# Start-up constant loads and the semaphores every engine waits on for them

A Trainium2 kernel in raw Bass, reviewed for correctness before it was run.

## The reference

~~~python
import numpy as np
import jax
import jax.numpy as jnp
def _softmax(x, axis=-1):
    return jax.nn.softmax(x, axis=axis)
def _gelu(x):
    return jax.nn.gelu(x, approximate=True)
def _silu(x):
    return jax.nn.silu(x)
def _sigmoid(x):
    return jax.nn.sigmoid(x)
def _layernorm(x, axis=-1, eps=1e-05):
    m = jnp.mean(x, axis=axis, keepdims=True)
    v = jnp.var(x, axis=axis, keepdims=True)
    return (x - m) / jnp.sqrt(v + eps)
def _scatter_add(tgt, idx, src, axis=0):
    return tgt.at[idx].add(src)
def _segment_sum(src, seg, n):
    return jax.ops.segment_sum(src, seg, n)
kernel_name = 'mk_adaln_attn_ffn_d1_seqx_r8_2bda4a'
def setup_inputs(seed: int=0):
    np.random.seed(seed)
    _w = jnp.asarray
    def _rec_inputs():
        import jax
        import jax.numpy as jnp
        _rk = jax.random.key(seed)
        x = -0.000125 + 0.9999 * jax.random.normal(jax.random.fold_in(_rk, 1), (64, 32, 512), jnp.float32)
        _lenS = 32 - jax.random.randint(jax.random.fold_in(_rk, 7), (64,), 0, max(1, 32 // 4) + 1, jnp.int32)
        _lenS2 = 32 - jax.random.randint(jax.random.fold_in(_rk, 8), (64,), 0, max(1, 32 // 4) + 1, jnp.int32)
        cond_128 = 0.0061147 + 1.02565 * jax.random.normal(jax.random.fold_in(_rk, 11), (64, 128), jnp.float32)
        fside_S_0 = -0.022604 + 0.987366 * jax.random.normal(jax.random.fold_in(_rk, 12), (32,), jnp.float32)
        return (x, cond_128, fside_S_0)
    x, cond_128, fside_S_0 = _rec_inputs()
    def _L0_cond_setup():
        import jax, jax.numpy as jnp
        import numpy as np
        K = 8
        T = 1.0
        D_EMBD = 128
        IN_C = 32
        OUT_C = 32
        BS = 32
        H = 512
        HID = 128
        key = jax.random.key(seed)
        ks = jax.random.split(key, 10)
        s = lambda fan_in: 1.0 / np.sqrt(fan_in)
        return {'x': jax.random.normal(ks[0], (BS, IN_C, H), dtype=jnp.float32), 'embedding': jax.random.normal(ks[1], (BS, D_EMBD), dtype=jnp.float32), 'W0': jax.random.normal(ks[2], (D_EMBD, HID), dtype=jnp.float32) * s(D_EMBD), 'b0': jnp.zeros((HID,), dtype=jnp.float32), 'W1': jax.random.normal(ks[3], (HID, HID), dtype=jnp.float32) * s(HID), 'b1': jnp.zeros((HID,), dtype=jnp.float32), 'W2': jax.random.normal(ks[4], (HID, K), dtype=jnp.float32) * s(HID), 'b2': jnp.zeros((K,), dtype=jnp.float32), 'weight': jax.random.normal(ks[5], (K, OUT_C, IN_C, 1), dtype=jnp.float32) * s(IN_C), 'bias_k': jax.random.normal(ks[6], (K, OUT_C), dtype=jnp.float32) * 0.1}
    _L0_cond_all = _L0_cond_setup()
    _L0_cond_in = {k: v for k, v in _L0_cond_all.items() if k in ('W0', 'b0', 'W1', 'b1', 'W2', 'b2', 'weight', 'bias_k')}
    del _L0_cond_all
    def _L0_attn_setup():
        import jax, jax.numpy as jnp
        import numpy as np
        Q_DIM = 512
        N_HEADS = 32
        HEAD_DIM = 128
        INNER = N_HEADS * HEAD_DIM
        EPS = 1e-06
        def rms_norm(x, w):
            xf = x.astype(jnp.float32)
            var = jnp.mean(xf * xf, axis=-1, keepdims=True)
            return (w.astype(jnp.float32) * xf * jax.lax.rsqrt(var + EPS)).astype(x.dtype)
        key = jax.random.key(seed)
        ks = jax.random.split(key, 12)
        s = 1.0 / np.sqrt(Q_DIM)
        return {'hidden_states': jax.random.normal(ks[0], (2, 256, Q_DIM), dtype=jnp.float32), 'Wq': jax.random.normal(ks[1], (Q_DIM, INNER), dtype=jnp.float32) * s, 'bq': jnp.zeros((INNER,), dtype=jnp.float32), 'Wk': jax.random.normal(ks[2], (Q_DIM, INNER), dtype=jnp.float32) * s, 'bk': jnp.zeros((INNER,), dtype=jnp.float32), 'Wv': jax.random.normal(ks[3], (Q_DIM, INNER), dtype=jnp.float32) * s, 'bv': jnp.zeros((INNER,), dtype=jnp.float32), 'Wo': jax.random.normal(ks[4], (INNER, Q_DIM), dtype=jnp.float32) * s, 'bo': jnp.zeros((Q_DIM,), dtype=jnp.float32), 'gq': jnp.ones((INNER,), dtype=jnp.float32), 'gk': jnp.ones((INNER,), dtype=jnp.float32)}
    _L0_attn_all = _L0_attn_setup()
    _L0_attn_in = {k: v for k, v in _L0_attn_all.items() if k in ('Wq', 'bq', 'Wk', 'bk', 'Wv', 'bv', 'Wo', 'bo', 'gq', 'gk')}
    del _L0_attn_all
    def _L0_cond2_setup():
        import jax, jax.numpy as jnp
        import numpy as np
        from jax import lax
        N, C_IN, L = (32, 32, 512)
        C_OUT, K, GROUPS = (32, 9, 4)
        C_DIM, PAD, STRIDE = (128, 4, 1)
        key = jax.random.key(seed)
        k1, k2, k3, k4, k5 = jax.random.split(key, 5)
        x = jax.random.normal(k1, (N, C_IN, L), dtype=jnp.float32)
        c = jax.random.normal(k2, (N, C_DIM), dtype=jnp.float32)
        weight = jax.random.normal(k3, (C_OUT, C_IN // GROUPS, K), dtype=jnp.float32)
        c_weight = jax.random.normal(k4, (C_OUT, C_DIM), dtype=jnp.float32)
        bias = jax.random.normal(k5, (C_OUT,), dtype=jnp.float32)
        return {'x': x, 'c': c, 'weight': weight, 'c_weight': c_weight, 'bias': bias}
    _L0_cond2_all = _L0_cond2_setup()
    _L0_cond2_in = {k: v for k, v in _L0_cond2_all.items() if k in ('weight', 'c_weight')}
    del _L0_cond2_all
    def _L0_ffn_setup():
        import jax, jax.numpy as jnp
        import numpy as np
        B, S, K, N = (4, 256, 512, 512)
        QMAX = 127.0
        key = jax.random.key(seed)
        k1, k2, k3, k4 = jax.random.split(key, 4)
        inp = jax.random.normal(k1, (B, S, K), dtype=jnp.float32)
        qweight_t = jax.random.randint(k2, (K, N), -127, 128, dtype=jnp.int8)
        wscale = jax.random.uniform(k3, (N,), dtype=jnp.float32, minval=0.001, maxval=0.02)
        bias = jax.random.normal(k4, (N,), dtype=jnp.float32)
        return {'inp': inp, 'qweight_t': qweight_t, 'wscale': wscale, 'bias': bias}
    _L0_ffn_all = _L0_ffn_setup()
    _L0_ffn_in = {k: v for k, v in _L0_ffn_all.items() if k in ('qweight_t', 'wscale', 'bias')}
    del _L0_ffn_all
    return {'x': x, 'cond_128': cond_128, 'fside_S_0': fside_S_0, 'L0_cond_W0': _L0_cond_in['W0'], 'L0_cond_b0': _L0_cond_in['b0'], 'L0_cond_W1': _L0_cond_in['W1'], 'L0_cond_b1': _L0_cond_in['b1'], 'L0_cond_W2': _L0_cond_in['W2'], 'L0_cond_b2': _L0_cond_in['b2'], 'L0_cond_weight': _L0_cond_in['weight'], 'L0_cond_bias_k': _L0_cond_in['bias_k'], 'L0_attn_Wq': _L0_attn_in['Wq'], 'L0_attn_bq': _L0_attn_in['bq'], 'L0_attn_Wk': _L0_attn_in['Wk'], 'L0_attn_bk': _L0_attn_in['bk'], 'L0_attn_Wv': _L0_attn_in['Wv'], 'L0_attn_bv': _L0_attn_in['bv'], 'L0_attn_Wo': _L0_attn_in['Wo'], 'L0_attn_bo': _L0_attn_in['bo'], 'L0_attn_gq': _L0_attn_in['gq'], 'L0_attn_gk': _L0_attn_in['gk'], 'L0_cond2_weight': _L0_cond2_in['weight'], 'L0_cond2_c_weight': _L0_cond2_in['c_weight'], 'L0_ffn_qweight_t': _L0_ffn_in['qweight_t'], 'L0_ffn_wscale': _L0_ffn_in['wscale'], 'L0_ffn_bias': _L0_ffn_in['bias']}
def reference(x, cond_128, fside_S_0, L0_cond_W0, L0_cond_b0, L0_cond_W1, L0_cond_b1, L0_cond_W2, L0_cond_b2, L0_cond_weight, L0_cond_bias_k, L0_attn_Wq, L0_attn_bq, L0_attn_Wk, L0_attn_bk, L0_attn_Wv, L0_attn_bv, L0_attn_Wo, L0_attn_bo, L0_attn_gq, L0_attn_gk, L0_cond2_weight, L0_cond2_c_weight, L0_ffn_qweight_t, L0_ffn_wscale, L0_ffn_bias):
    import jax
    import jax.numpy as jnp
    def _L0_cond_ref(x, embedding, W0, b0, W1, b1, W2, b2, weight, bias_k):
        import jax, jax.numpy as jnp
        import numpy as np
        K = 8
        T = 1.0
        D_EMBD = 128
        IN_C = 32
        OUT_C = 32
        BS = 32
        H = 512
        HID = 128
        h = jax.nn.gelu(embedding @ W0 + b0, approximate=False)
        h = jax.nn.gelu(h @ W1 + b1, approximate=False)
        att = jax.nn.softmax((h @ W2 + b2) / T, axis=-1)
        agg_w = jnp.einsum('bk,koi->boi', att, weight[..., 0])
        agg_b = att @ bias_k
        out = jnp.einsum('boi,bih->boh', agg_w, x) + agg_b[:, :, None]
        return out
    def _L0_attn_ref(hidden_states, Wq, bq, Wk, bk, Wv, bv, Wo, bo, gq, gk):
        import jax, jax.numpy as jnp
        import numpy as np
        Q_DIM = 512
        N_HEADS = 32
        HEAD_DIM = 128
        INNER = N_HEADS * HEAD_DIM
        EPS = 1e-06
        def rms_norm(x, w):
            xf = x.astype(jnp.float32)
            var = jnp.mean(xf * xf, axis=-1, keepdims=True)
            return (w.astype(jnp.float32) * xf * jax.lax.rsqrt(var + EPS)).astype(x.dtype)
        B, S, _ = hidden_states.shape
        q = hidden_states @ Wq + bq
        k = hidden_states @ Wk + bk
        v = hidden_states @ Wv + bv
        q = rms_norm(q, gq)
        k = rms_norm(k, gk)
        q = q.reshape(B, S, N_HEADS, HEAD_DIM).transpose(0, 2, 1, 3)
        k = k.reshape(B, S, N_HEADS, HEAD_DIM).transpose(0, 2, 1, 3)
        v = v.reshape(B, S, N_HEADS, HEAD_DIM).transpose(0, 2, 1, 3)
        scale = 1.0 / np.sqrt(HEAD_DIM)
        attn = jnp.einsum('bhqd,bhkd->bhqk', q.astype(jnp.float32), k.astype(jnp.float32)) * scale
        attn = jax.nn.softmax(attn, axis=-1)
        out = jnp.einsum('bhqk,bhkd->bhqd', attn, v.astype(jnp.float32))
        out = out.transpose(0, 2, 1, 3).reshape(B, S, INNER).astype(hidden_states.dtype)
        return out @ Wo + bo
    def _L0_cond2_ref(x, c, weight, c_weight, bias):
        import jax, jax.numpy as jnp
        import numpy as np
        from jax import lax
        N, C_IN, L = (32, 32, 512)
        C_OUT, K, GROUPS = (32, 9, 4)
        C_DIM, PAD, STRIDE = (128, 4, 1)
        out = lax.conv_general_dilated(x, weight, window_strides=(STRIDE,), padding=[(PAD, PAD)], dimension_numbers=('NCH', 'OIH', 'NCH'), feature_group_count=GROUPS)
        ctx = jnp.einsum('nd,od->no', c, c_weight)
        out = out + ctx[:, :, None] + bias[None, :, None]
        return out
    def _L0_ffn_ref(inp, qweight_t, wscale, bias):
        import jax, jax.numpy as jnp
        import numpy as np
        B, S, K, N = (4, 256, 512, 512)
        QMAX = 127.0
        Bb, Ss, Kk = inp.shape
        x = inp.reshape(Bb * Ss, Kk)
        amax = jnp.max(jnp.abs(x), axis=1, keepdims=True)
        iscale = amax / QMAX
        q = jnp.clip(jnp.round(x / jnp.maximum(iscale, 1e-12)), -QMAX, QMAX).astype(jnp.int8)
        d = jnp.matmul(q, qweight_t, preferred_element_type=jnp.int32)
        out = d.astype(jnp.float32) * iscale * wscale[None, :] + bias[None, :]
        return out.reshape(Bb, Ss, -1)
    x = x + _L0_attn_ref(_L0_cond_ref(x, cond_128, L0_cond_W0, L0_cond_b0, L0_cond_W1, L0_cond_b1, L0_cond_W2, L0_cond_b2, L0_cond_weight, L0_cond_bias_k), L0_attn_Wq, L0_attn_bq, L0_attn_Wk, L0_attn_bk, L0_attn_Wv, L0_attn_bv, L0_attn_Wo, L0_attn_bo, L0_attn_gq, L0_attn_gk)
    x = x + _L0_ffn_ref(_L0_cond2_ref(x, cond_128, L0_cond2_weight, L0_cond2_c_weight, fside_S_0), L0_ffn_qweight_t, L0_ffn_wscale, L0_ffn_bias)
    return x
_drawn_inputs = setup_inputs
def setup_inputs(seed=0):
    import zlib
    import numpy as np
    out = dict(_drawn_inputs(seed))
    spreads = {'L0_cond_b0': (0.0, 0.629),
     'L0_cond_b1': (0.0, 0.424),
     'L0_cond_b2': (0.0, 0.399),
     'L0_attn_bq': (0.0, 0.348),
     'L0_attn_bk': (0.0, 0.724),
     'L0_attn_bv': (0.0, 0.1),
     'L0_attn_bo': (0.0, 0.1),
     'L0_attn_gq': (1.0, 0.6),
     'L0_attn_gk': (1.0, 0.6)}
    factors = {'L0_ffn_bias': 8.0, 'L0_cond_bias_k': 4.279}
    for name, (base, spread) in spreads.items():
        noise = np.random.default_rng([zlib.crc32(name.encode()), seed]).standard_normal(out[name].shape)
        drawn = base * np.exp(spread * noise) if base else spread * noise
        out[name] = jnp.asarray(drawn.astype(out[name].dtype))
    for name, factor in factors.items():
        out[name] = (out[name] * factor).astype(out[name].dtype)
    return out
~~~

## The kernel before

This version failed with a semaphore race:

~~~text
SemaphoreRace: PE (I-785) waits for semaphore $100 s_cst >= 16, which can be met by SP (I-52) (incremented it to 16) and also by SP (I-53) (incremented it to 32): on hardware the wait may pass after either.
~~~

Parts that the change does not touch are left out, as marked.

~~~python
from contextlib import ExitStack
import numpy as np
import concourse.bass as bass
from concourse import mybir
BATCH, SEQ, DM = 64, 32, 512
ROWS = BATCH * SEQ
P = 128
QUADS = P // SEQ
GROUPS = ROWS // P
HALVES = 2
HG = GROUPS // HALVES
HROWS = HG * P
CHUNK = 512
CHUNKS = HROWS // CHUNK
HEADS, HD = 32, 128
INNER = HEADS * HD
KT = DM // P
PAIRS = HEADS // 2
PIECE = 2 * KT * HD
VN = 4 * HD
NEXP = 8
CD = 128
TAPS, TPAR = 9, 4
TSETS = -(-TAPS // TPAR)
PAD = TAPS // 2
XW = DM + 2 * PAD
EPS = 1e-6
SCALE = float(HD) ** -0.5
QMAX = 127.0
ROUND = 1.5 * 2.0 ** 23
PACK = {}
# ... lines 32 to 38 left out
PACK_COLS = _at
UNITS = PAIRS * HG
PROJ = 4 * HEADS
PIECES = HEADS + 2 * PAIRS
VTILES = HEADS // 4 * HG
def program(nc, x, pack, rowc, wqk, wvo, qw, out):
    f32, f32r, bf16 = mybir.dt.float32, mybir.dt.float32r, mybir.dt.bfloat16
    i8, i32 = mybir.dt.int8, mybir.dt.int32
    ACT = mybir.ActivationFunctionType
    ALU = mybir.AluOpType
    AX = mybir.AxisListType.X
    x1d = nc.dram_tensor("x1_scratch", (ROWS, DM), f32).ap()
    ctx = ExitStack()
    with ctx:
        def sb(name, shape, dt, stack=ctx):
            return stack.enter_context(nc.sbuf_tensor(name, shape, dt))
        def sem(name):
            return ctx.enter_context(nc.semaphore(name))
        cst = sb("cst", [P, PACK_COLS], f32)
        rows = sb("rows", [P, 3, DM], f32)
        ones = sb("ones", [P, P], f32)
# ... lines 60 to 69 left out
        def c_(name):
            return cst[:, PACK[name]]
        attn = ExitStack()
        hTh = sb("hTh", [P, KT, HROWS], f32r, attn)
# ... lines 74 to 81 left out
        woh = [sb(f"woh{i}", [P, PIECE], f32r, attn) for i in range(2)]
        wol = [sb(f"wol{i}", [P, PIECE], f32r, attn) for i in range(2)]
        mean = sb("mean", [P, HG * SEQ + HG], f32, attn)
        rr = sb("rr", [P, HG, SEQ], f32, attn)
        bd = sb("bd", [P, HG, P], f32, attn)
        bdb = sb("bdb", [P, HG, P], f32r, attn)
        bsh = sb("bsh", [P, 2, HG, SEQ], f32, attn)
        onesr = sb("onesr", [P, P], f32r, attn)
        phase = ExitStack()
        acc = sb("acc", [P, 2, HROWS], f32, phase)
        qk = [[sb(f"{n}T{i}", [P, HROWS], f32, phase) for i in range(2)] for n in "qk"]
        sq = [sb(f"sq{i}", [P, CHUNK], f32, phase) for i in range(4)]
        phase.close()
        phase = ExitStack()
        gel1 = sb("gel1", [P, BATCH], f32, phase)
        gel2 = sb("gel2", [P, BATCH], f32, phase)
        gw = sb("gw", [P, BATCH, NEXP], f32, phase)
        phase.close()
        phase = ExitStack()
        vt = sb("vt", [P, HG, VN], f32, phase)
        oh = [sb(f"oh{i}", [P, 2, P], f32r, phase) for i in range(2)]
        ol = [sb(f"ol{i}", [P, 2, P], f32r, phase) for i in range(2)]
        pt = [sb(f"pt{i}", [P, 2, HG, P], f32, phase) for i in range(2)]
        sma = sb("sma", [P, 2 * HG, SEQ], f32, phase)
        smb = sb("smb", [P, 2 * HG, SEQ], f32, phase)
        smx = sb("smx", [P, 2 * HG], f32, phase)
        smr = sb("smr", [P, 2 * HG], f32, phase)
        phase.close()
        attn.close()
        ffn = ExitStack()
        SL = 4
        xim = [sb(f"xim{i}", [P, QUADS, XW], f32, ffn) for i in range(SL)]
        xg = [sb(f"xg{i}", [P, DM], f32, ffn) for i in range(SL)]
        qwi = sb("qwi", [P, KT, DM], i8, ffn)
        qwb = sb("qwb", [P, KT, DM], bf16, ffn)
        ident = sb("ident", [P, P], bf16, ffn)
        yc = [sb(f"yc{i}", [P, DM], f32, ffn) for i in range(2)]
        qf = [sb(f"qf{i}", [P, DM], f32, ffn) for i in range(2)]
        qr = [sb(f"qr{i}", [P, DM], f32, ffn) for i in range(2)]
        qb = [sb(f"qb{i}", [P, DM], bf16, ffn) for i in range(2)]
        qT = [sb(f"qTr{i}", [P, KT, P], bf16, ffn) for i in range(2)]
        st = [sb(f"st{i}", [P, 4], f32, ffn) for i in range(SL)]
        zz = [sb(f"zz{i}", [P, DM], f32, ffn) for i in range(2)]
        zo = [sb(f"zo{i}", [P, DM], f32, ffn) for i in range(SL)]
        ffn.close()
        ps = ctx.enter_context(nc.psum_tensor("ps", [P, 8, 512], f32))
        s_cst = sem("s_cst")
        s_rows = sem("s_rows")
        s_x = sem("s_x")
        s_raw = [sem("s_raw0"), sem("s_raw1")]
        s_cut = sem("s_cut")
        s_split = sem("s_split")
        s_init = sem("s_init")
        s_gs = sem("s_gs")
        s_hc = sem("s_hc")
        s_bv = sem("s_bv")
        s_mlp = sem("s_mlp")
        s_gel = sem("s_gel")
        s_rep = sem("s_rep")
        s_att = sem("s_att")
        s_atx = sem("s_atx")
        s_mp = sem("s_mp")
        s_mp1 = sem("s_mp1")
        s_mix = sem("s_mix")
        s_bd = sem("s_bd")
        s_bsh = sem("s_bsh")
        s_bdb = sem("s_bdb")
        s_ht = sem("s_ht")
        s_hth = sem("s_hth")
        s_htl = sem("s_htl")
        s_proj = sem("s_proj")
        s_pev = sem("s_pev")
        s_acc = sem("s_acc")
        s_sc = sem("s_sc")
        s_sev = sem("s_sev")
        s_tot = sem("s_tot")
        s_mean = sem("s_mean")
        s_sqrt = sem("s_sqrt")
        s_sm = sem("s_sm")
        s_exp = sem("s_exp")
        s_pt = sem("s_pt")
        s_v = sem("s_v")
        s_vev = sem("s_vev")
        s_pv = sem("s_pv")
        s_oh = sem("s_oh")
        s_ol = sem("s_ol")
        s_y = sem("s_y")
        s_ya = sem("s_ya")
        s_x1 = sem("s_x1")
        s_qw = sem("s_qw")
        s_fin = sem("s_fin")
        s_qwb = sem("s_qwb")
        s_xim = [sem(f"s_xim{i}") for i in range(SL)]
# ... lines 175 to 180 left out
        s_qT = sem("s_qT")
        s_d = sem("s_d")
        s_xb = sem("s_xb")
        s_z = sem("s_z")
        s_zo = sem("s_zo")
        s_out = [sem(f"s_out{i}") for i in range(SL)]
        VB, Y0, S0, O0 = (0, 1, 6, 7), 2, 4, 4
        def rnd(t):
            return t.bitcast(f32)
        VLEAD = 9
        YLEAD = VLEAD + 1
        FILL, TURN = YLEAD + 2, 4 * HG
        PT = TURN // HG
        TURNS = UNITS // TURN - 1
        def run_units(eng, step):
            for k in range(FILL):
                step(0, k)
            with eng.Fori(0, TURNS) as i:
                for k in range(FILL, FILL + TURN):
                    step(i, k)
            for k in range(FILL, TURN + YLEAD):
                step(TURNS, k)
        def live(i, k):
            return k >= 0 and not (isinstance(i, int) and TURN * i + k >= UNITS)
        def run_groups(eng, step):
            for k in range(2 * SL - 1):
                step(0, k)
            with eng.Fori(0, GROUPS // SL - 2) as i:
                for k in range(2 * SL - 1, 3 * SL - 1):
                    step(i, k)
            for k in range(2 * SL - 1, 3 * SL - 1):
                step(GROUPS // SL - 2, k)
        def there(i, k):
            return k >= 0 and not (isinstance(i, int) and SL * i + k >= GROUPS)
        def products(c):
            n = 4 * SEQ * NEXP
            return prod[:, (c % 2) * n:(c % 2 + 1) * n].rearrange("p (g m e) -> p g m e", g=4, e=NEXP)
        def mix_products(eng, c):
            wide = [P, 4, SEQ, NEXP]
            return eng.tensor_tensor(
                products(c), c_("mix").rearrange("p (o m e) -> p o m e", o=1, e=NEXP).to_broadcast(wide),
                att[:, 4 * c:4 * c + 4, :].rearrange("p g (o e) -> p g o e", o=1).to_broadcast(wide), ALU.mult)
        block = ctx.enter_context(nc.Block())
        @block.sync
        def _(sp):
            early = PACK["mix"].start
            sp.dma_start(cst[:, 0:early], pack[:, 0:early]).then_inc(s_cst, 16)
            sp.dma_start(cst[:, early:], pack[:, early:]).then_inc(s_cst, 16)
            xr = x.rearrange("(h g p) n -> h p g n", h=HALVES, p=P)
            x1r = x1d.rearrange("(h g p) n -> h p g n", h=HALVES, p=P)
            xo = xin.rearrange("p (g n) -> p g n", g=HG)
            for h in range(HALVES):
                if h:
                    sp.wait_ge(s_pt, h * PAIRS)
                sp.dma_start(xo, xr[h]).then_inc(s_x, 16)
                for s in range(2):
                    if h:
                        sp.wait_ge(s_split, h * PIECES + s - 1)
                    sp.dma_start(raw[s][:], wqk[s]).then_inc(s_raw[s], 16)
                if h:
                    sp.wait_ge(s_ya, h * UNITS)
                    sp.dma_start(x1r[h - 1], yacc[:]).then_inc(s_x1, 16)
                with sp.Fori(1, HEADS // 2) as i:
                    for s in range(2):
                        sp.wait_ge(s_split, 2 * i + (h * PIECES + s - 1))
                        sp.dma_start(raw[s][:], wqk[bass.ds(2 * i + s, 1)].rearrange("a p n -> p (a n)")
                                     ).then_inc(s_raw[s], 16)
                with sp.Fori(0, PAIRS) as i:
                    for s in range(2):
                        sp.wait_ge(s_split, 2 * i + (h * PIECES + HEADS + s - 1))
                        sp.dma_start(raw[s][:], wvo[bass.ds(2 * i + s, 1)].rearrange("a p n -> p (a n)")
                                     ).then_inc(s_raw[s], 16)
            chan = x1d.rearrange("(g q i) n -> g i q n", q=QUADS, i=SEQ)
            rowg = x1d.rearrange("(g p) n -> g p n", p=P)
            outg = out.rearrange("(g p) n -> g p n", p=P)
            def load(g, s):
                for t in range(TPAR):
                    sp.dma_start(xim[s][32 * t:32 * t + 32, :, PAD - t:PAD - t + DM],
                                 chan[bass.ds(g, 1)].rearrange("a i q n -> i (a q) n")).then_inc(s_xim[s], 16)
            def rows_in(g, s):
                sp.dma_start(xg[s][:], rowg[bass.ds(g, 1)].rearrange("a p n -> p (a n)")).then_inc(s_xg[s], 16)
            def result(g, s):
                sp.wait_ge(s_zo, g + 1)
                sp.dma_start(outg[bass.ds(g, 1)].rearrange("a p n -> p (a n)"), zo[s][:]).then_inc(s_out[s], 16)
            sp.wait_ge(s_fin, 1)
            sp.wait_ge(s_x1, 16)
            for c in range(CHUNKS):
                for s in range(c * SL // CHUNKS, (c + 1) * SL // CHUNKS):
                    load(s, s)
                sp.wait_ge(s_ya, HALVES * UNITS - HG + (c + 1) * HG // CHUNKS)
                g = slice(c * HG // CHUNKS, (c + 1) * HG // CHUNKS)
                sp.dma_start(x1r[HALVES - 1][:, g], yacc[:, g]).then_inc(s_x1, 16)
            for s in range(SL):
                rows_in(s, s)
            for s in range(SL):
                sp.wait_ge(s_cv, s + 1)
                load(s + SL, s)
            sp.wait_ge(s_x1, 16 * (HALVES - 1 + CHUNKS))
            with sp.Fori(1, GROUPS // SL - 1) as i:
                for s in range(SL):
                    sp.wait_ge(s_cv, SL * i + s + 1)
                    load(SL * i + s + SL, s)
                    result(SL * i + s - SL, s)
                    rows_in(SL * i + s, s)
            for g in range(GROUPS - SL, GROUPS):
                result(g - SL, g % SL)
                rows_in(g, g % SL)
            for g in range(GROUPS - SL, GROUPS):
                result(g, g % SL)
            for s in range(SL):
                sp.wait_ge(s_out[s], 16 * (GROUPS // SL))
        @block.gpsimd
        def _(pool):
            pool.dma_start(rows[:], rowc).then_inc(s_rows, 16)
            nc.gpsimd.memset(ones[:], 1.0).then_inc(s_init, 1)
            nc.gpsimd.memset(bd[:], 0.0).then_inc(s_init, 1)
            nc.gpsimd.memset(rnd(bdb[:]), 0.0).then_inc(s_init, 1)
            nc.gpsimd.memset(rnd(onesr[:]), 1.0).then_inc(s_init, 1)
            def split(h, k, s, n, used, hi, lo):
                if used:
                    pool.wait_ge(*used)
                pool.wait_ge(s_raw[s], 16 * n)
                nc.gpsimd.tensor_tensor(hi, raw[s][:], ones[:, 0:1].to_broadcast([P, PIECE]), ALU.mult
                                        ).then_inc(s_cut, 1)
                pool.wait_ge(s_cut, h * PIECES + k + 1)
                nc.gpsimd.tensor_tensor(lo, raw[s][:], rnd(hi), ALU.subtract).then_inc(s_split, 1)
            pool.wait_ge(s_cst, 32)
            pool.wait_ge(s_att, 6)
            mix_products(nc.gpsimd, 1).then_inc(s_mp1, 1)
            pool.wait_ge(s_init, 4)
            for h in range(HALVES):
                for s in range(2):
                    split(h, s, s, h * (PIECES // 2) + 1, h and (s_v, h * VTILES), w1h[s], w1l[s])
                with pool.Fori(1, HEADS // 2) as i:
                    for s in range(2):
                        split(h, 2 * i + s, s, h * (PIECES // 2) + i + 1, (s_proj, h * PROJ + 8 * i + 4 * (s - 1)),
                              w1h[s], w1l[s])
                def v_weights(n, slot, m, used):
                    c = slice(m * PIECE, (m + 1) * PIECE)
                    split(h, HEADS + 4 * n + 3 + m, 1 - m, h * (PIECES // 2) + HEADS // 2 + 2 * n + 2 + m, used,
                          wv[slot][:, 0, c], wv[slot][:, 1, c])
                def o_weights(i, s, used):
                    piece = 4 * i + 2 + 3 * s
                    split(h, HEADS + piece, s, h * (PIECES // 2) + HEADS // 2 + 2 * i + 2 + s, used,
                          woh[s][:], wol[s][:])
                for m in range(2):
                    c = slice(m * PIECE, (m + 1) * PIECE)
                    split(h, HEADS + m, m, h * (PIECES // 2) + HEADS // 2 + 1, h and (s_v, h * VTILES),
                          wv[0][:, 0, c], wv[0][:, 1, c])
                o_weights(0, 0, h and (s_y, h * UNITS))
                pool.wait_ge(s_sc, h * HEADS + HEADS)
                pool.wait_ge(s_acc, h * PROJ + PROJ)
                for s in range(2):
                    nc.gpsimd.memset(pt[s][:], 0.0).then_inc(s_ptz, 1)
                for m in range(2):
                    v_weights(0, 1, m, (s_proj, (h + 1) * PROJ))
                o_weights(0, 1, h and (s_y, h * UNITS))
                with pool.Fori(0, HEADS // 8 - 1) as j:
                    for n in range(1, 3):
                        i = 2 * j + n
                        o_weights(i, 0, (s_y, h * UNITS + 2 * HG * i - HG))
                        for m in range(2):
                            v_weights(i, (n + 1) % 2, m, (s_v, h * VTILES + HG * i))
                        o_weights(i, 1, (s_y, h * UNITS + 2 * HG * i))
                for s in range(2):
                    split(h, PIECES - 2 + s, s, (h + 1) * (PIECES // 2),
                          (s_y, h * UNITS + HG * (PAIRS - 3 + s)), woh[s][:], wol[s][:])
            pool.wait_ge(s_v, HALVES * VTILES)
            pool.wait_ge(s_pt, HALVES * PAIRS)
            nc.gpsimd.memset(ident[:], 0.0).then_inc(s_init, 1)
            for s in range(SL):
                nc.gpsimd.memset(xim[s][:, :, 0:PAD], 0.0)
                last = nc.gpsimd.memset(xim[s][:, :, DM:XW], 0.0)
            last.then_inc(s_fin, 1)
            pool.wait_ge(s_init, 5)
            nc.gpsimd.affine_select(out=ident[:], in_=ident[:], compare_op=ALU.not_equal, fill=1.0, base=0,
                                    pattern=[[-1, P]], channel_multiplier=1).then_inc(s_fin, 1)
            with pool.Fori(0, GROUPS // SL) as i:
                for s in range(SL):
                    pool.wait_ge(s_xg[s], 16 * i + 16)
                    nc.gpsimd.tensor_tensor(xg[s][:], xg[s][:], rows[:, 2, :], ALU.add).then_inc(s_xb, 1)
        @block.tensor
        def _(pe):
            mm = nc.tensor.matmul
            pe.wait_ge(s_cst, 16)
            mm(ps[:, 4, 0:BATCH], c_("w0"), c_("cT"), start=True, stop=True).then_inc(s_mlp, 1)
            for q in range(QUADS):
                last = mm(ps[32 * q:32 * q + 32, 7, 0:GROUPS], c_("ccw"),
                          c_("cTq")[:, q * GROUPS:(q + 1) * GROUPS], start=True, stop=True,
                          tile_position=(0, 32 * q))
            last.then_inc(s_mlp, 1)
            pe.wait_ge(s_gel, 1)
            mm(ps[:, 5, 0:BATCH], c_("w1"), gel1[:], start=True, stop=True).then_inc(s_mlp, 1)
            pe.wait_ge(s_rep, 1)
            pe.wait_ge(s_init, 4)
            for q in range(QUADS):
                last = mm(ps[32 * q:32 * q + 32, 6, 0:GROUPS * NEXP], ones[:, 0:32],
                          gw[:].rearrange("p (g q) e -> p q g e", q=QUADS)[:, q], start=True, stop=True,
                          tile_position=(0, 32 * q))
            last.then_inc(s_mlp, 1)
            def proj(h, i, s, first):
                pe.wait_ge(s_split, h * PIECES + i + 1)
                for m in range(4):
                    if not first:
                        pe.wait_ge(s_pev, h * PROJ + 4 * i + m - 3)
                    elif m < 2:
                        pe.wait_ge(s_htl, h * 2 * KT + (m + 1) * KT + 1 - m)
                    c = m % 2
                    for kt in range(KT):
                        w = slice((m // 2) * KT * HD + kt * HD, (m // 2) * KT * HD + (kt + 1) * HD)
                        for j, (a, b) in enumerate(((w1h, hTh), (w1l, hTh), (w1h, hTl))):
                            last = mm(ps[:, m, :], a[s][:, w], b[:, kt, c * CHUNK:(c + 1) * CHUNK],
                                      start=kt == 0 and j == 0, stop=kt == KT - 1 and j == 2)
                    last.then_inc(s_proj, 1)
            def scores(h, i, s, first):
                pe.wait_ge(s_pev, h * PROJ + 4 * i + 4)
                if not first:
                    pe.wait_ge(s_sev, h * HEADS + i - 1)
                for g in range(HG):
                    for q in range(QUADS):
                        r = slice(g * P + 32 * q, g * P + 32 * q + 32)
                        last = mm(ps[32 * q:32 * q + 32, S0 + s, g * SEQ:(g + 1) * SEQ], qk[0][s][:, r],
                                  qk[1][s][:, r], start=True, stop=True, tile_position=(0, 32 * q))
                last.then_inc(s_sc, 1)
            for h in range(HALVES):
                pe.wait_ge(s_x, 16 * h + 16)
                if h:
                    pe.wait_ge(s_vev, h * VTILES)
                def biased(t):
                    if t == 0:
                        pe.wait_ge(s_bdb, h + 1)
# ... lines 412 to 486 left out
                                       h * PIECES + HEADS + 8 * i + 2 * n + 3 + n % 2)
                        pe.wait_ge(s_ol, h * UNITS + TURN * i + u + 1)
                        if u >= 2:
                            pe.wait_ge(s_ya, h * UNITS + TURN * i + u - 1)
                        for hh in range(2):
                            for j, (a, b) in enumerate(((oh, woh), (ol, woh), (oh, wol))):
                                last = mm(ps[:, Y0 + u % 2, :], a[u % 2][:, hh, :],
                                          b[s][:, hh * DM:(hh + 1) * DM], start=hh == 0 and j == 0,
                                          stop=hh == 1 and j == 2)
                        last.then_inc(s_y, 1)
                run_units(pe, step)
            def group(i, k):
                if there(i, k):
                    n = SL * i + k
                    pe.wait_ge(s_xim[k % SL], 64 * i + 64 * (k // SL) + 64)
                    if k >= SL:
                        pe.wait_ge(s_yc, n - 3)
                    for t in range(TSETS):
                        for q in range(QUADS):
                            last = mm(ps[32 * q:32 * q + 32, k % SL, :],
                                      c_("convw")[:, t * SEQ:(t + 1) * SEQ],
                                      xim[k % SL][:, q, t * TPAR:t * TPAR + DM], start=t == 0,
                                      stop=t == TSETS - 1, tile_position=(0, 32 * q))
                    last.then_inc(s_cv, 1)
                v = k - 2
                if there(i, v):
                    pe.wait_ge(s_q, 6 * SL * i + 6 * v + 6)
                    if v >= 2:
                        pe.wait_ge(s_qT, SL * i + v - 1)
                    else:
                        pe.wait_ge(s_fin, 2)
                    for kt in range(KT):
                        last = nc.tensor.transpose(ps[:, 4 + v % 2, 0:256].bitcast(bf16)[:, kt * P:(kt + 1) * P],
                                                   qb[v % 2][:, kt * P:(kt + 1) * P], ident[:])
                    last.then_inc(s_tr, 1)
                w = k - 3
                if there(i, w):
                    pe.wait_ge(s_qT, SL * i + w + 1)
                    if w >= 2:
                        pe.wait_ge(s_z, SL * i + w - 1)
                    elif w == 0:
                        pe.wait_ge(s_qwb, 1)
                    for kt in range(KT):
                        last = mm(ps[:, 6 + w % 2, :], qT[w % 2][:, kt, :], qwb[:, kt, :], start=kt == 0,
                                  stop=kt == KT - 1)
                    last.then_inc(s_d, 1)
            pe.wait_ge(s_ya, HALVES * UNITS)
            pe.wait_ge(s_vev, HALVES * VTILES)
            run_groups(pe, group)
        @block.scalar
        def _(act):
            fn = nc.scalar.activation
            act.wait_ge(s_mlp, 1)
            fn(gel1[:], ps[:, 4, 0:BATCH], ACT.Gelu, bias=c_("b0")).then_inc(s_gel, 1)
            act.wait_ge(s_mlp, 3)
            fn(gel2[:], ps[:, 5, 0:BATCH], ACT.Gelu, bias=c_("b1")).then_inc(s_gel, 1)
            act.wait_ge(s_att, 3)
            fn(att[:], att[:], ACT.Exp).then_inc(s_atx, 1)
            def blocks(h):
                act.wait_ge(s_init, 4)
                if h:
                    act.wait_ge(s_ht, h * 2 * KT)
                for c in range(CHUNKS):
                    act.wait_ge(s_mix, CHUNKS * h + c + 1)
                    for q in range(QUADS):
                        r = slice(32 * q, 32 * q + 32)
                        last = fn(bd[r, 4 * c:4 * c + 4, r], mixT[r, h * HG + 4 * c:h * HG + 4 * c + 4, :], ACT.Copy)
                    last.then_inc(s_bd, 1)
            blocks(0)
            for h in range(HALVES):
                for t in range(2 * KT):
                    act.wait_ge(s_ht, h * 2 * KT + t + 1)
                    fn(hTh[:, t % KT, (t // KT) * CHUNK:(t // KT + 1) * CHUNK], ps[:, VB[t % 4], :], ACT.Copy
                       ).then_inc(s_hth, 1)
                def evac(i, s, j, first):
                    n = 2 * i + s
                    fn(hcur[s][:], hc[:, :, bass.ds(n, 1)].rearrange("p a o -> p (a o)"), ACT.Copy).then_inc(s_hc, 1)
                    act.wait_ge(s_hc, h * HEADS + n + 1)
                    bq, bk, _, g, gb = (hcur[s][:, j:j + 1] for j in range(5))
                    for m in range(4):
                        c = slice((m % 2) * CHUNK, (m % 2 + 1) * CHUNK)
                        act.wait_ge(s_proj, h * PROJ + 4 * n + m + 1)
                        if not first:
                            act.wait_ge(s_acc, h * PROJ + 4 * n + m - 3)
                        fn(sq[m][:], ps[:, m, :], ACT.Square, bias=bq if m < 2 else bk)
                        if j and m == 0:
                            act.wait_ge(s_sc, h * HEADS + n - 1)
                        if m < 2:
                            fn(qk[0][s][:, c], ps[:, m, :], ACT.Identity, bias=gb, scale=g).then_inc(s_pev, 1)
                        else:
                            fn(qk[1][s][:, c], ps[:, m, :], ACT.Identity, bias=bk).then_inc(s_pev, 1)
                act.wait_ge(s_gs, 2)
                evac(0, 0, 0, True)
                evac(0, 1, 0, False)
                with act.Fori(1, HEADS // 2) as i:
                    evac(i, 0, 1, False)
                    evac(i, 1, 1, False)
                act.wait_ge(s_mean, 3 * h + 2)
                fn(mean[:], mean[:], ACT.Sqrt).then_inc(s_sqrt, 1)
                def exps(i, n):
                    act.wait_ge(s_sm, h * 6 * PAIRS + 6 * PT * i + 6 * n + 3)
                    fn(smb[:], sma[:], ACT.Exp).then_inc(s_exp, 1)
                exps(0, 0)
                if h + 1 < HALVES:
                    blocks(h + 1)
                def step(i, k):
                    if k % 2 == 0 and live(i, k - 2):
                        n = (k - 2) // 2
                        act.wait_ge(s_v, h * VTILES + TURN // 2 * i + n + 1)
                        if n >= HG:
                            act.wait_ge(s_pv, h * UNITS + TURN * i + 2 * HG * (n // HG - 1) + HG + n % HG + 1)
                        fn(vt[:, n % HG, :], ps[:, VB[n % 4], :], ACT.Copy).then_inc(s_vev, 1)
                    if live(i, k) and k % HG == 7 and live(i, k + HG):
                        exps(i, k // HG + 1)
                    u = k - VLEAD
                    if live(i, u):
                        s = (u // HG) % 2
                        if u % HG == 0:
                            fn(bvp[s][:], hc[:, 2, bass.ds(2 * PT * i + 2 * (u // HG), 2)], ACT.Copy
                               ).then_inc(s_bv, 1)
                            act.wait_ge(s_bv, h * PAIRS + PT * i + u // HG + 1)
                        act.wait_ge(s_pv, h * UNITS + TURN * i + u + 1)
                        if u >= 2:
                            act.wait_ge(s_y, h * UNITS + TURN * i + u - 1)
                        for hh in range(2):
                            last = fn(oh[u % 2][:, hh, :], ps[:, O0 + u % 2, hh * P:(hh + 1) * P], ACT.Identity,
                                      bias=bvp[s][:, hh:hh + 1])
                        last.then_inc(s_oh, 1)
                run_units(act, step)
            act.wait_ge(s_ya, HALVES * UNITS)
            act.dma_start(qwi[:].rearrange("p k n -> p (k n)").bitcast(i32), qw).then_inc(s_qw, 16)
            def group(i, k):
                if k == 2:
                    act.wait_ge(s_qw, 16)
                    fn(qwb[:], qwi[:], ACT.Copy).then_inc(s_qwb, 1)
                if there(i, k):
                    n = SL * i + k
                    act.wait_ge(s_cst, 32)
                    act.wait_ge(s_cv, n + 1)
                    if k >= 2:
                        act.wait_ge(s_q, 6 * n - 6)
                    fn(yc[k % 2][:], ps[:, k % SL, :], ACT.Identity, bias=convb[:, bass.ds(n, 1)]
                       ).then_inc(s_yc, 1)
                v = k - 2
                if there(i, v):
                    act.wait_ge(s_tr, SL * i + v + 1)
                    if v >= 2:
                        act.wait_ge(s_d, SL * i + v - 1)
                    fn(qT[v % 2][:].rearrange("p k r -> p (k r)"), ps[:, 4 + v % 2, 0:256].bitcast(bf16),
                       ACT.Copy).then_inc(s_qT, 1)
            run_groups(act, group)
        @block.vector
        def _(dve):
            tt, ts, stt = nc.vector.tensor_tensor, nc.vector.tensor_scalar, nc.vector.scalar_tensor_tensor
            red = nc.vector.tensor_reduce
            dve.wait_ge(s_cst, 32)
            nc.vector.tensor_copy(hc[:, 0:3, :].rearrange("p a n -> p (a n)"),
                                  cst[:, PACK["bq"].start:PACK["bv"].stop])
            tt(hc[:, 3, :], c_("gq"), c_("gk"), ALU.mult).then_inc(s_gs, 1)
            dve.wait_ge(s_gs, 1)
            tt(hc[:, 4, :], hc[:, 3, :], c_("bq"), ALU.mult).then_inc(s_gs, 1)
            dve.wait_ge(s_mlp, 2)
            ts(convb[:], ps[:, 7, 0:GROUPS], c_("fside"), None, ALU.add)
            dve.wait_ge(s_gel, 2)
            tt(gw[:], gel2[:].rearrange("p (b o) -> p b o", o=1).to_broadcast([P, BATCH, NEXP]),
               c_("w2").rearrange("p (o e) -> p o e", o=1).to_broadcast([P, BATCH, NEXP]), ALU.mult
               ).then_inc(s_rep, 1)
            a3 = amt[:, 0:GROUPS].rearrange("p (g o) -> p g o", o=1).to_broadcast([P, GROUPS, NEXP])
            r3 = amt[:, GROUPS:].rearrange("p (g o) -> p g o", o=1).to_broadcast([P, GROUPS, NEXP])
            dve.wait_ge(s_mlp, 4)
            tt(att[:], ps[:, 6, 0:GROUPS * NEXP].rearrange("p (g e) -> p g e", e=NEXP),
               c_("b2").rearrange("p (o e) -> p o e", o=1).to_broadcast([P, GROUPS, NEXP]), ALU.add
               ).then_inc(s_att, 1)
            dve.wait_ge(s_att, 1)
            red(amt[:, 0:GROUPS], att[:], AX, ALU.max).then_inc(s_att, 1)
            dve.wait_ge(s_att, 2)
            tt(att[:], att[:], a3, ALU.subtract).then_inc(s_att, 1)
            dve.wait_ge(s_atx, 1)
            red(amt[:, GROUPS:], att[:], AX, ALU.add).then_inc(s_att, 1)
            dve.wait_ge(s_att, 4)
            nc.vector.reciprocal(amt[:, GROUPS:], amt[:, GROUPS:]).then_inc(s_att, 1)
            dve.wait_ge(s_att, 5)
            tt(att[:], att[:], r3, ALU.mult).then_inc(s_att, 1)
            dve.wait_ge(s_att, 6)
            def mixing(c):
                if c == 1:
                    dve.wait_ge(s_mp1, 1)
                else:
                    if c:
                        dve.wait_ge(s_mix, c)
                    mix_products(nc.vector, c).then_inc(s_mp, 1)
                    dve.wait_ge(s_mp, max(1, c))
                red(mixT[:, 4 * c:4 * c + 4, :], products(c), AX, ALU.add).then_inc(s_mix, 1)
            def biases(h):
                if h:
                    dve.wait_ge(s_ht, h * 2 * KT)
                    dve.wait_ge(s_bdb, h)
                share = atts[:, h * HG:(h + 1) * HG].rearrange("p (g o) -> p g o", o=1).to_broadcast([P, HG, SEQ])
                for n, w in enumerate(("kb", "kbl")):
                    last = tt(bsh[:, n], share,
                              c_(w).rearrange("p (o i) -> p o i", o=1).to_broadcast([P, HG, SEQ]), ALU.mult)
                last.then_inc(s_bsh, 1)
# ... lines 689 to 848 left out
def kernel(x, cond_128, fside_S_0, L0_cond_W0, L0_cond_b0, L0_cond_W1, L0_cond_b1, L0_cond_W2, L0_cond_b2,
# ... lines 850 to 866 left out
    a[:, PACK["mix"]] = np.tile(mix.reshape(SEQ, -1), (QUADS, 1))
# ... lines 868 to 871 left out
    a[:, PACK["kb"]] = np.tile(kb, (QUADS, 1))
    a[:, PACK["kbl"]] = np.tile(kbl, (QUADS, 1))
# ... lines 874 to 876 left out
    a[:, PACK["pick"]] = np.tile(pick, (QUADS, 1))
    sign = np.zeros((SEQ, 1), f)
    sign[0:NEXP], sign[NEXP:2 * NEXP] = 1.0, -1.0
    a[:, PACK["sign"]] = np.tile(sign, (QUADS, 1))
    a[:, PACK["ccw"]] = np.asarray(L0_cond2_c_weight).T
    a[:, PACK["fside"]] = np.tile(np.asarray(fside_S_0), QUADS)[:, None]
# ... lines 883 to 903 left out
    qw = np.ascontiguousarray(np.asarray(L0_ffn_qweight_t).reshape(KT, P, DM).transpose(1, 0, 2)).view(np.int32)
    arrays = {"x": np.asarray(x).reshape(ROWS, DM), "pack": a, "rowc": rowc, "wqk": wqk, "wvo": wvo,
              "qw": qw.reshape(P, KT * DM // 4)}
    arrays = {k: np.ascontiguousarray(v) for k, v in arrays.items()}
    nc = bacc.Bacc("TRN2", target_bir_lowering=False, num_devices=1)
    aps = [nc.dram_tensor(k, v.shape, mybir.dt.from_np(v.dtype), kind="ExternalInput").ap()
           for k, v in arrays.items()]
    out = nc.dram_tensor("out", (ROWS, DM), mybir.dt.float32, kind="ExternalOutput").ap()
# ... lines 912 to 915 left out
~~~

## The change

The packed constants arrive in two transfers so that the conditioning network can start before the mixing, attention and convolution constants land. Each transfer now has its own semaphore: `s_net` for the columns ahead of `mix`, and `s_cst` for the rest. The tensor engine starts on `s_net`. The other users wait for the second transfer through `s_cst`, and the tensor engine also waits on it before the convolution stage.

~~~diff
--- before.py
+++ after.py
@@ -124,8 +124,9 @@
         zz = [sb(f"zz{i}", [P, DM], f32, ffn) for i in range(2)]
         zo = [sb(f"zo{i}", [P, DM], f32, ffn) for i in range(SL)]
         ffn.close()
         ps = ctx.enter_context(nc.psum_tensor("ps", [P, 8, 512], f32))
+        s_net = sem("s_net")
         s_cst = sem("s_cst")
         s_rows = sem("s_rows")
         s_x = sem("s_x")
         s_raw = [sem("s_raw0"), sem("s_raw1")]
@@ -223,9 +224,9 @@
         block = ctx.enter_context(nc.Block())
         @block.sync
         def _(sp):
             early = PACK["mix"].start
-            sp.dma_start(cst[:, 0:early], pack[:, 0:early]).then_inc(s_cst, 16)
+            sp.dma_start(cst[:, 0:early], pack[:, 0:early]).then_inc(s_net, 16)
             sp.dma_start(cst[:, early:], pack[:, early:]).then_inc(s_cst, 16)
             xr = x.rearrange("(h g p) n -> h p g n", h=HALVES, p=P)
             x1r = x1d.rearrange("(h g p) n -> h p g n", h=HALVES, p=P)
             xo = xin.rearrange("p (g n) -> p g n", g=HG)
@@ -303,9 +304,9 @@
                 nc.gpsimd.tensor_tensor(hi, raw[s][:], ones[:, 0:1].to_broadcast([P, PIECE]), ALU.mult
                                         ).then_inc(s_cut, 1)
                 pool.wait_ge(s_cut, h * PIECES + k + 1)
                 nc.gpsimd.tensor_tensor(lo, raw[s][:], rnd(hi), ALU.subtract).then_inc(s_split, 1)
-            pool.wait_ge(s_cst, 32)
+            pool.wait_ge(s_cst, 16)
             pool.wait_ge(s_att, 6)
             mix_products(nc.gpsimd, 1).then_inc(s_mp1, 1)
             pool.wait_ge(s_init, 4)
             for h in range(HALVES):
@@ -361,9 +362,9 @@
                     nc.gpsimd.tensor_tensor(xg[s][:], xg[s][:], rows[:, 2, :], ALU.add).then_inc(s_xb, 1)
         @block.tensor
         def _(pe):
             mm = nc.tensor.matmul
-            pe.wait_ge(s_cst, 16)
+            pe.wait_ge(s_net, 16)
             mm(ps[:, 4, 0:BATCH], c_("w0"), c_("cT"), start=True, stop=True).then_inc(s_mlp, 1)
             for q in range(QUADS):
                 last = mm(ps[32 * q:32 * q + 32, 7, 0:GROUPS], c_("ccw"),
                           c_("cTq")[:, q * GROUPS:(q + 1) * GROUPS], start=True, stop=True,
@@ -529,8 +530,9 @@
                     for kt in range(KT):
                         last = mm(ps[:, 6 + w % 2, :], qT[w % 2][:, kt, :], qwb[:, kt, :], start=kt == 0,
                                   stop=kt == KT - 1)
                     last.then_inc(s_d, 1)
+            pe.wait_ge(s_cst, 16)
             pe.wait_ge(s_ya, HALVES * UNITS)
             pe.wait_ge(s_vev, HALVES * VTILES)
             run_groups(pe, group)
         @block.scalar
@@ -620,9 +622,9 @@
                     act.wait_ge(s_qw, 16)
                     fn(qwb[:], qwi[:], ACT.Copy).then_inc(s_qwb, 1)
                 if there(i, k):
                     n = SL * i + k
-                    act.wait_ge(s_cst, 32)
+                    act.wait_ge(s_cst, 16)
                     act.wait_ge(s_cv, n + 1)
                     if k >= 2:
                         act.wait_ge(s_q, 6 * n - 6)
                     fn(yc[k % 2][:], ps[:, k % SL, :], ACT.Identity, bias=convb[:, bass.ds(n, 1)]
@@ -638,9 +640,9 @@
         @block.vector
         def _(dve):
             tt, ts, stt = nc.vector.tensor_tensor, nc.vector.tensor_scalar, nc.vector.scalar_tensor_tensor
             red = nc.vector.tensor_reduce
-            dve.wait_ge(s_cst, 32)
+            dve.wait_ge(s_cst, 16)
             nc.vector.tensor_copy(hc[:, 0:3, :].rearrange("p a n -> p (a n)"),
                                   cst[:, PACK["bq"].start:PACK["bv"].stop])
             tt(hc[:, 3, :], c_("gq"), c_("gk"), ALU.mult).then_inc(s_gs, 1)
             dve.wait_ge(s_gs, 1)
~~~

## The check

The check is the build for the chip, then a run in the instruction-level simulator with its race detector on. The run must end, and the outputs must be finite and agree with the reference within bounds. The ways it can end:

A. it passes
B. a data race: two accesses to the same memory (SBUF, PSUM or DRAM) that nothing orders, a PSUM bank conflict among them
C. a semaphore race: a wait that different increments can meet, or an increment or clear that is not ordered with a wait and can change what the wait sees
D. deadlock or hang: instructions wait on each other for ever, whether the build finds the cycle, the simulator stops, or the run times out
E. NaN or inf turns up in an output or on the way
F. wrong values: finite, but they differ from the reference by more than the check allows
G. a read of memory that was never written or still holds another tile's data, or an access out of bounds
H. the build refuses the kernel: no space, an operand or instruction that the hardware rules do not allow, or a check of the builder such as low-precision accumulation
I. the chip stops the program with an error

## The review, before the run

**The old fault.** Two DMAs added 16 each to `s_cst`, and PE waited for 16. A DMA increment is the sum of separate engine completions, so 16 did not identify the first transfer. Now `s_net` and `s_cst` each have one producer and a final value of 16. All five waits ask for 16: `s_net` on PE, and `s_cst` on Pool, PE, ACT and DVE. No wait for 32 is left in the shown code. Only the full increment of one DMA can meet each wait, and the ACT wait repeated inside `group` is a level test that stays true.

**Who reads the first part, and what orders it.**
- PE reads `w0`, `cT`, `ccw`, `cTq` and `w1` after `pe.wait_ge(s_net, 16)`.
- ACT reads `b0` after `s_mlp` 1 and `b1` after `s_mlp` 3. Both increments come from matmuls behind the `s_net` wait, so the order carries over.
- DVE no longer waits directly for the first DMA. It reads `fside` after `s_mlp` 2, `w2` after that and `s_gel` 2, and `b2` after `s_mlp` 4. These inherit the `s_net` wait through PE and the `s_cst` wait directly, so either half is safe for them.

**Least trusted place.** DVE's first instructions copy `cst[:, PACK["bq"].start:PACK["bv"].stop]` and multiply `gq` by `gk`. Only `dve.wait_ge(s_cst, 16)` precedes them. They are safe if those columns lie at or after `PACK["mix"].start`. If any lie before it, this is a read with no wait on the first DMA's own semaphore, where the old wait for 32 covered both. The table order is in the omitted lines. The split's purpose and the name `s_net` suggest that only network operands precede `mix`. Attention biases and gains are not needed by the network, so they most likely come later. The same layout must keep `ccw`, `cTq`, `w1`, `b0` and `b1` before `mix`.

**Who reads the second part.**
- Pool reads `mix` after `s_cst` 16 and `s_att` 6.
- DVE reads `mix`, `kb` and `kbl` after its own `s_cst` wait.
- PE reads `convw` after the added `pe.wait_ge(s_cst, 16)`. The DMA finished long before, so the wait cannot block.
- ACT reads `convb`, which DVE wrote. The `s_cst` wait there is harmless.

**Deadlock.** Both DMAs head the SP queue with no wait in front. Neither depends on an engine, so no new wait can close a cycle.

**Neighbouring semaphores, in case another ambiguous wait was hidden.**
- `s_xim[s]` gets 4 × 16 = 64 per load and is waited at multiples of 64. The next load of that slot follows `s_cv`, so it follows PE's wait.
- `s_raw[s]` gets one DMA per refill, gated by `s_split`, and Pool waits `16 * n`.
- `s_x1` reaches 16 and is waited at 16 by SP before the next increment. The final wait is `16 * (HALVES - 1 + CHUNKS)` = 48, which is all three DMAs.
- `s_xg[s]` refills follow `s_zo` for the previous group in the slot.
- `s_mp` is DVE only, reaching 1, 2 and 3 at chunks 0, 2 and 3, and the waits `max(1, c)` agree. Pool's product has its own `s_mp1`.

**Product buffers.** `products(c)` alternates two halves. Chunk 2 waits `s_mix` 2 and chunk 3 waits `s_mix` 3, so earlier reductions have finished.

**PSUM.** Early results use banks 4, 7, 5 and 6 in turn, and the change moves none. The group stage still waits on `s_ya` and `s_vev`.

**Space and numerics.** One more semaphore fits in the 256 on the core, of which some are reserved: about 70 are declared, and the old `s_cst` was number 100. No tile, shape, dtype or arithmetic changes. The slices `0:early` and `early:` still cover every column.

What remains is the hidden column order and the possibility that the early stop in the previous run concealed a second fault elsewhere.

A 0.74, B 0.12, C 0.05, D 0.02, E 0.01, F 0.03, G 0.01, H 0.01, I 0.01

Forecast: A

## The result

The version passed the check.

## Why

**The wait that failed before.** In the version before, both constant loads carried `.then_inc(s_cst, 16)` and PE waited `pe.wait_ge(s_cst, 16)`. The race report names SP's I-52 and I-53 as two ways to meet that wait.

The Trainium skill's page "DMA: Bandwidth & Descriptors" gives the mechanism. The +16 of one DMA is a count made up from up to 16 engines, so two DMAs in flight on one semaphore can fill each other's count.

The new version gives the first load `s_net`. The lines shown hold one DMA increment of 16 for each of `s_net` and `s_cst`, and every wait shown asks for 16. If the left-out lines add no other increment, a full 16 means that the one named transfer has landed.

**Every user had to be renumbered.** `s_cst` now stops at 16. Pool, ACT and DVE each had a wait for 32, and all three were changed. A 32 left on DVE would have stopped it before its first instruction. A 32 left in ACT's `group` would have hung the run at the convolution stage (neither was run).

**Readers that lost a direct wait.** The old 32 on DVE counted both transfers, while the new 16 counts only the second. DVE still reads `fside` behind `dve.wait_ge(s_mlp, 2)` and `b2` behind `dve.wait_ge(s_mlp, 4)`. Those increments come from matmuls that PE issues after `pe.wait_ge(s_net, 16)`, so the first transfer is ordered by way of PE. ACT's reads of `b0` and `b1` inherit the same order through `s_mlp` 1 and 3.

**The copy of `bq` to `bv` and the product `gq` × `gk`.** These run straight after `dve.wait_ge(s_cst, 16)`, with no wait on `s_net`. They are ordered if their columns start at or after `PACK["mix"].start`. The column table is in the omitted lines. The clean run with the race detector on fits that layout.

**PE's reads of `convw`.** The added `pe.wait_ge(s_cst, 16)` stands before `run_groups(pe, group)`. PE is also ordered indirectly: it waits for `s_rep`, which DVE raises after its own `s_cst` wait. The added line makes the dependence local, and nothing shown proves that it was needed. It cannot close a cycle, because both loads stand at the head of SP's code with no wait in front.

**What the evidence does not settle.** The pass covers the whole kernel, so it also clears the left-out lines for this run. It does not say how close the outputs are to the bounds. It does not show whether the early start on `s_net` saves time. No run shows the alternative of keeping one semaphore and raising PE's wait to 32.

## On a chip

Nothing shown ran on a chip. The one-DMA-per-semaphore scheme for the constants matches what the skill's DMA page says a full count of 16 means, but a simulator pass does not measure real arrival times or whether the split saves time.

## The review in hindsight

The review was right. The deciding step was counting producers and waits after the split: "Now `s_net` and `s_cst` each have one producer and a final value of 16", followed by the check that no wait for 32 was left in the shown code. That closes the reported race and rules out the obvious hang.

It also found the real side effect of the change, that DVE no longer waits directly for the first transfer. It sorted the readers into those that inherit `s_net` through `s_mlp` and those with only the `s_cst` wait. Choosing the `bq` to `bv` copy as the least trusted place was a fair caution, since the hidden table decides which transfer loads those columns and the review said so.

One small gap is that it said the DMA "finished long before" PE's `convw` wait without naming the chain that shows it. The earlier wait on `s_rep`, raised by DVE behind `s_cst`, is that chain and already orders those reads.

## What to carry to other kernels

When two DMAs in flight share a semaphore, a wait for the first 16 does not identify the first transfer, so give each transfer its own semaphore or wait for the total. After such a split, find every wait on the old semaphore and recompute its number, because the old total may no longer be reached, or may now stand for a later transfer. Then list which readers relied on the old total to cover both transfers, and find for each one a direct wait or a chain through another engine that still orders it.
